# A change to a kernel

A Trainium2 kernel in Tile for eight cores. Each change is traced through the code before it is run; then its result is given, and at the end why.

## The inputs

From the reference program:

~~~python
kernel_name = 'mk_adj_resnorm_d1_adj_r2_c4870f'
_drawn_inputs = setup_float32
def setup_float32(seed: int=0):
    np.random.seed(seed)
    _w = jnp.asarray
    def _rec_inputs():
        import jax
        import jax.numpy as jnp
        _gk = jax.random.key(0)
        x = -0.001547 + 1.001 * jax.random.normal(jax.random.fold_in(_gk, 1), (1354, 64), jnp.float32)
        _w = (1.0 + jnp.arange(1354, dtype=jnp.float32)) ** (-0.5)
        _w = _w / _w.mean()
        _pij = jnp.clip(0.0118168 * _w[:, None] * _w[None, :], 0.0, 1.0)
        _a = jax.random.uniform(jax.random.fold_in(_gk, 2), (1354, 1354)) < _pij
        _a = jnp.logical_or(_a, jnp.eye(1354, dtype=bool))
        _af = _a.astype(jnp.float32)
        _af = _af * jax.random.uniform(jax.random.fold_in(_gk, 3), (1354, 1354), jnp.float32, 0.05, 1)
        adj = _af
        return (x, adj)
    x, adj = _rec_inputs()
    def _L0_gnn_setup():
        import jax, jax.numpy as jnp
        import numpy as np
        def _laplacian(A):
            d = jnp.sum(A, axis=-1)
            dinv = 1.0 / jnp.sqrt(d)
            return A * dinv[:, None] * dinv[None, :]
        def _poly(A, theta):
            t = jax.nn.sigmoid(theta)
            N = A.shape[-1]
            P = jnp.eye(N, dtype=A.dtype)
            seg = P
            for i in range(theta.shape[0]):
                seg = seg @ A
                P = P + seg * t[i]
            return P
        key = jax.random.key(0)
        k1, k2, k3, k4 = jax.random.split(key, 4)
        N, DIN, DOUT, K_CHEB = (2048, 64, 64, 2)
        return {'x': jax.random.normal(k1, (N, DIN), dtype=jnp.float32), 'A': jax.random.uniform(k2, (N, N), dtype=jnp.float32), 'theta': jax.random.normal(k3, (K_CHEB,), dtype=jnp.float32), 'W': jax.random.normal(k4, (DOUT, DIN), dtype=jnp.float32) / np.float32(np.sqrt(DIN)), 'b': jnp.zeros((DOUT,), dtype=jnp.float32), 'k': 4}
    _L0_gnn_all = _L0_gnn_setup()
    _L0_gnn_in = {k: v for k, v in _L0_gnn_all.items() if k in ('theta', 'W', 'b')}
    del _L0_gnn_all
    return {'x': x, 'adj': adj, 'L0_gnn_theta': _L0_gnn_in['theta'], 'L0_gnn_W': _L0_gnn_in['W'], 'L0_gnn_b': _L0_gnn_in['b']}
def setup_float32(seed=0):
    import zlib
    import numpy as np
    out = dict(_drawn_inputs(seed))
    spreads = {'L0_gnn_b': (0.0, 0.1)}
    factors = {'L0_gnn_theta': 64.0}
    for name, (base, spread) in spreads.items():
        noise = np.random.default_rng([zlib.crc32(name.encode()), seed]).standard_normal(out[name].shape)
        drawn = base * np.exp(spread * noise) if base else spread * noise
        out[name] = jnp.asarray(drawn.astype(out[name].dtype))
    for name, factor in factors.items():
        out[name] = (out[name] * factor).astype(out[name].dtype)
    return out
def setup_inputs():
    return {k: jnp.asarray(v).astype(jnp.bfloat16) for k, v in setup_float32(0).items()}
~~~

## The kernel

This version passes the check below.

~~~python
import numpy as np
import concourse.bass as bass
from concourse import mybir
BF = mybir.dt.bfloat16
F32 = mybir.dt.float32
ALU = mybir.AluOpType
ACTF = mybir.ActivationFunctionType
ET = mybir.EngineType
N = 1354
R = 176
NT = 11
NB = 11
HB = (80, 96)
HO = (0, 80)
def region(b, h):
    c, o = (b // 2, b % 2) if b < 6 else ((3, 0), (4, 0), (3, 1), (5, 0), (4, 1))[b - 6]
    return c, o * R + HO[h]
def col(t):
    return 2 * t if t < 5 else 2 * (t - 5) + 1
CH = [(0, 256), (256, 512), (512, 768), (768, 1024), (1024, 1280), (1280, N)]
def input_shard_spec():
    return {}
def kernel(tc, ins, outs):
    nc = tc.nc
    x, A, theta, W, bias, out = (
        ins["x"], ins["adj"], ins["L0_gnn_theta"], ins["L0_gnn_W"], ins["L0_gnn_b"], outs[0],
    )
    G8 = [list(range(8))]
    sync = mybir.DependencyInfo(mybir.DependencyClass.Sync, mybir.DependencyReason.DATA)
    tab = np.zeros((8, 128, 16), np.float32)
    for r in range(8):
        for m in range(16):
            tab[r, 16 * r + m, m] = 1.0
    tabd = nc.inline_tensor(tab.reshape(1024, 16), name="rank_rows")
    pid = nc.sync.partition_id()
    apid = nc.scalar.partition_id()
    with tc.sbuf_pool(name="sb", bufs=1) as sb, tc.psum_pool(name="ps", bufs=2) as pp, tc.psum_pool(name="pT", bufs=1) as pT:
        def ps(shape, dt=F32):
            return pp.tile(shape, dt, tag="ps", name="ps")
        def st(shape, dt, name):
            return sb.tile(shape, dt, name=name)
        Aa = st([128, NT, N], BF, "Aa")
        own = st([96, 2, 8 * R], BF, "own")
        ATf = st([128, NT * R + 32], BF, "ATf")
        Lf = st([128, NT * R + 32], BF, "Lf")
        AT = ATf[:, 0:NT * R].rearrange("p (t r) -> p t r", r=R)
        L = Lf[:, 0:NT * R].rearrange("p (t r) -> p t r", r=R)
        E = st([128, 16], F32, "E")
        Ed = st([128, 12, 16], F32, "Ed")
        junk = st([96, 2, N], BF, "junk")
        ident = st([128, 128], BF, "ident")
        idf = st([128, 128], F32, "idf")
        zz = st([128, 2 * R], BF, "zz")
        xj = st([128, 10, 64], BF, "xj")
        xl = st([74, 64], BF, "xl")
        xT = st([64, NB, 128], BF, "xT")
        cen = st([64, 64], BF, "cen")
        xW = st([128, NB, 64], BF, "xW")
        Wt = st([64, 64], BF, "Wt")
        WT = st([64, 64], BF, "WT")
        xo = st([96, 2, 64], BF, "xo")
        bb = st([96, 64], BF, "bb")
        xb = st([96, 2, 64], F32, "xb")
        xbm = st([96, 2], F32, "xbm")
        th = st([128, 2], BF, "th")
        tt = st([128, 2], F32, "tt")
        eps = st([96, 1], F32, "eps")
        warm = st([96, 1], F32, "warm")
        sg = [st([128, 2 * R], BF, f"sg{i}") for i in range(3)]
        Gh = [st([128, 2 * R + 32], BF, f"Gh{i}") for i in range(3)]
        xWh = st([128, 6, 64], BF, "xWh")
        xbc = st([96, 2, 64], F32, "xbc")
        sco = st([96, 2], F32, "sco")
        epb = st([96, 2], F32, "epb")
        W6 = (2 * R, 2 * R, 2 * R, 2 * R, 2 * R, R)
        Gt = [st([128, W6[i]], F32, f"G{i}") for i in range(6)]
        St = [st([128, W6[i] + 32], BF, f"S{i}") for i in range(6)]
        dk = st([128, 12], F32, "dk")
        sel = st([36, 12], BF, "sel")
        lk = st([128, 12], F32, "lk")
        rd = st([128, 12], F32, "rd")
        u0 = st([128, 12, 1], BF, "u0")
        yk = st([128, 12], F32, "yk")
        u1 = st([128, 12, 2], BF, "u1")
        yo = st([96, 2], F32, "yo")
        wo = st([96, 2], F32, "wo")
        res = st([96, 2, 64], BF, "res")
        every = st([88, 16, 64], BF, "every")
        dp = st([96, 2, 2], F32, "dp")
        dsum = st([96, 2], F32, "dsum")
        sdo = st([96, 2], F32, "sdo")
        sto = st([96, 2], F32, "sto")
        yt = st([96, 2], F32, "yt")
        co = st([96, 2], F32, "co")
        cj = st([128, 12], F32, "cj")
        e = st([128, 12], F32, "e")
        ic3 = st([128, 3, 12], BF, "ic3")
        icS = st([36, 128], BF, "icS")
        icT = st([36, 12, 128], BF, "icT")
        t8 = st([96, 2, 8], F32, "t8")
        top = st([96, 2, 15, 8], F32, "top")
        TT = st([128, 2, 3, 8, 32], F32, "TT")
        cand = st([128, 2, 3, 3, 8], F32, "cand")
        with tc.collective(replica_groups=G8, shared_outs=[dk[:], yk[:], cj[:], every[:]], sems=5) as cc, \
                tc.manual_schedule(engines={ET.PE, ET.Activation, ET.DVE, ET.SP, ET.Pool}):
            s_d, s_y, s_w, s_o, s_p = cc.sems
            nc.vector.memset(eps[:], 1e-5)
            nc.scalar.dma_start(out=th[:], in_=theta[:].partition_broadcast(128))
            nc.scalar.activation(warm[:], eps[:], ACTF.Sigmoid)
            def own_rows(dst, src, eng, pid, eng1, r1):
                v = src[0:1280, :].rearrange("(b m) j -> b m j", m=128)
                ra = nc.s_assert_within(pid * 16 + 1280 - ((pid + 3) >> 3) * 48, 0, 1344,
                                        skip_runtime_bounds_check_because="16 * rank + 1280, 48 less from rank 5 on")
                rb = nc.s_assert_within((pid & 3) * 16 + 1290, 0, 1348,
                                        skip_runtime_bounds_check_because="16 * (rank mod 4) + 1290")
                eng.dma_start(out=dst[0:80, 0], in_=v[0:5, bass.ds(pid * 16, 16), :])
                eng1.dma_start(out=dst[0:80, 1], in_=v[5:10, bass.ds(r1 * 16, 16), :])
                eng.dma_start(out=dst[80:90, 1], in_=src[bass.ds(ra, 10), :])
                eng.dma_start(out=dst[90:96, 1], in_=src[bass.ds(rb, 6), :])
            def load_rows(i, t0=0, t1=10, after=None):
                c0, c1 = CH[i]
                d = nc.sync.dma_start(out=Aa[:, t0:t1, c0:c1],
                                      in_=A[128 * t0:128 * t1, c0:c1].rearrange("(t p) j -> p t j", p=128))
                if after is not None:
                    tc.add_manual_dep(d.ins, after.ins.name, sync,
                                      reason="exchanges go ahead of the rows in the DMA queue")
            def load_last(i, after=None):
                c0, c1 = CH[i]
                d = nc.sync.dma_start(out=Aa[0:74, 10, c0:c1], in_=A[1280:N, c0:c1])
                if after is not None:
                    tc.add_manual_dep(d.ins, after.ins.name, sync,
                                      reason="exchanges go ahead of the rows in the DMA queue")
            own_rows(own[:, :, 0:N], A, nc.sync, pid, nc.scalar, apid)
            nc.sync.dma_start(out=xj[:], in_=x[0:1280, :].rearrange("(p b) f -> p b f", b=10))
            load_rows(0, 0, 7)
            nc.sync.dma_start(out=E[:], in_=tabd[bass.ds(pid * 128, 128), :])
            nc.gpsimd.memset(ident[:], 0.0)
            nc.gpsimd.affine_select(out=ident[:], in_=ident[:], compare_op=ALU.not_equal, fill=1.0, base=0,
                                    pattern=[[-1, 128]], channel_multiplier=1)
            nc.gpsimd.dma_start(out=xl[:], in_=x[1280:N, :])
            nc.gpsimd.dma_start(out=Wt[:], in_=W[:, :])
            nc.gpsimd.memset(cen[:], -1.0 / 64)
            nc.gpsimd.affine_select(out=cen[:], in_=cen[:], compare_op=ALU.not_equal, fill=1.0 - 1.0 / 64, base=0,
                                    pattern=[[-1, 64]], channel_multiplier=1)
            nc.gpsimd.memset(sel[:], 0.0)
            for z in range(3):
                nc.gpsimd.affine_select(out=sel[:], in_=sel[:], compare_op=ALU.not_equal, fill=1.0, base=-12 * z,
                                        pattern=[[-1, 12]], channel_multiplier=1)
            nc.vector.memset(zz[:], 0.0)
            nc.vector.memset(own[:, :, N:8 * R], 0.0)
            nc.vector.memset(Gt[4][:], 0.0)
            nc.vector.memset(Gt[5][:], 0.0)
            for i in range(6):
                nc.vector.memset(St[i][:, W6[i]:], 0.0)
            for i in range(3):
                nc.vector.memset(Gh[i][:, 2 * R:], 0.0)
            nc.vector.memset(xo[:], 0.0)
            nc.vector.memset(dp[:], 0.5)
            nc.vector.memset(ATf[:, NT * R:], 0.0)
            nc.vector.memset(Lf[:, NT * R:], 0.0)
            nc.vector.memset(top[:], 0.0)
            nc.vector.memset(t8[:], 0.0)
            nc.vector.tensor_copy(idf[:], ident[:])
            nc.scalar.activation(tt[:], th[:], ACTF.Sigmoid)
            nc.scalar.activation(warm[:], eps[:], ACTF.Abs_reciprocal_sqrt)
            Tf = [pT.tile([128, 512], F32, tag=f"T{i}", name="T") for i in range(6)]
            Tb = [v[:, 0:2 * R] for v in Tf]
            def pair(v):
                return v.rearrange("p (o r) -> p o r", r=R)
            def t_zero(c):
                nc.tensor.matmul(Tb[c][:], zz[:, 0:128], zz[:], start=True, stop=False, skip_group_check=True)
            for c in (0, 1, 2, 3, 4, 5, 0, 1, 2, 3, 4):
                t_zero(c)
            nc.gpsimd.dma_start(out=bb[:], in_=bias[:].partition_broadcast(96))
            gpid = nc.gpsimd.partition_id()
            def own_sum(h, k):
                m = HB[h]
                i = nc.vector.tensor_scalar(junk[0:m, h, 0:k], own[0:m, h, 0:k], 1.0, 0.0, ALU.mult, ALU.add,
                                            accum_out=dp[0:m, h, 0:1])
                nc.scalar.activation(junk[0:m, h, k:N], own[0:m, h, k:N], ACTF.Copy, accum_out=dp[0:m, h, 1:2])
                return i
            def own_t(h, pa, ts):
                m = HB[h]
                return [nc.tensor.transpose(pa[:, k, 0:m], own[0:m, h, 128 * t:128 * t + 128], ident[0:m, 0:m])
                        for k, t in enumerate(ts)]
            v0, v2, v3 = (Tb[c][:].bitcast(BF) for c in (0, 2, 3))
            pa0 = v3[:, 0:640].rearrange("p (t m) -> p t m", m=80)
            pa3 = v0[:, 0:240].rearrange("p (t m) -> p t m", m=80)
            pa2 = v0[:, 240:336].unsqueeze(1)
            px1 = v2[0:64, 0:256].rearrange("p (b n) -> p b n", n=128)
            pxl = v2[0:64, 256:330]
            own_sum(0, 900)
            own_t(0, pa0, range(8))
            own_t(0, pa3, range(8, 11))
            di = own_sum(1, 900)
            nc.vector.tensor_tensor(dsum[:], dp[:, :, 0], dp[:, :, 1], ALU.add)
            own_pat = "R (b s) f -> S (R s) (b f)"
            inc = cc.remote_dma_broadcast_einops(dk[:], dsum[:], remote_sem=s_d, repeat=own_pat, sizes={"s": 16, "b": 6})
            cc.wait_inc(s_d, inc, acquire=[dk[:]])
            pa1 = ps([128, 10, 96], BF)
            oi = own_t(1, pa1, range(10))
            own_t(1, pa2, [10])
            nc.vector.tensor_copy(AT[:, 8:, 0:80], pa3)
            nc.vector.tensor_copy(AT[:, 10, 80:R], pa2[:, 0, :])
            nc.vector.tensor_copy(AT[:, 0:8, 0:80], pa0)
            nc.scalar.copy(AT[:, 5:10, 80:R], pa1[:, 5:10])
            nc.vector.tensor_copy(AT[:, 0:5, 80:R], pa1[:, 0:5])
            load_rows(0, 7, 10, oi[4])
            load_last(0)
            load_rows(1, 0, 5)
            xTv = xT[:, 0:10, :].rearrange("d b p -> d (b p)").rearrange("d (p b) -> d b p", b=10)
            px0 = ps([64, 8, 128], BF)
            for b in range(8, 10):
                nc.tensor.transpose(px1[:, b - 8, :], xj[:, b, :], ident[:])
            nc.tensor.transpose(pxl, xl[:], ident[0:74, 0:74])
            nc.scalar.copy(xTv[:, 8:10], px1)
            nc.scalar.copy(xT[:, 10, 0:74], pxl)
            for b in range(8):
                nc.tensor.transpose(px0[:, b, :], xj[:, b, :], ident[:])
            t_zero(3)
            t_zero(2)
            def t_init(c):
                o, i = ((pair(Tb[c][:]), AT[:, 2 * c:2 * c + 2, :]) if c < 3 else
                        (pair(Tb[c][:]), AT[:, 6:9:2, :] if c == 3 else AT[:, 7:11:3, :]) if c < 5 else
                        (Tb[5][:, 0:R], AT[:, 9, :]))
                nc.scalar.activation(o, i, ACTF.Copy, scale=tt[:, 0:1])
            def t_diag(*bs):
                c, o = region(bs[0], 0)
                o += 16 * bs[0]
                k = col(bs[0])
                if len(bs) == 1:
                    v, d = Tb[c][:, o:o + 16], Ed[:, k, :]
                else:
                    v = Tf[c][:, o:o + 384].rearrange("p (o w) -> p o w", w=192)[:, :, 0:16]
                    d = Ed[:, k:col(bs[1]) + 1:col(bs[1]) - k, :]
                nc.vector.tensor_tensor(v, v, d, ALU.add)
            nc.scalar.activation(u0[:, :, 0], dk[:], ACTF.Abs_reciprocal_sqrt)
            nc.scalar.activation(sdo[:], dsum[:], ACTF.Abs_reciprocal_sqrt)
            nc.vector.reciprocal(rd[:], dk[:])
            nc.scalar.activation(lk[:], rd[:], ACTF.Copy, scale=tt[:, 1:2])
            def scale_rows(eng, t):
                k = slice(col(t), col(t) + 1)
                if eng is nc.scalar:
                    nc.scalar.activation(L[:, t, :], AT[:, t, :], ACTF.Copy, scale=lk[:, k])
                elif eng is nc.gpsimd:
                    eng.tensor_scalar(L[:, t, :], AT[:, t, :], lk[:, k], None, ALU.mult)
                elif t < 2:
                    return eng.tensor_scalar(L[:, t, :], AT[:, t, :], rd[:, k], tt[:, 1:2], ALU.mult, ALU.mult)
                else:
                    return eng.tensor_scalar(L[:, t, :], AT[:, t, :], lk[:, k], None, ALU.mult)
            li = [scale_rows(nc.vector, t) for t in (0, 1, 2, 3, 4, 6, 10)]
            scale_rows(nc.gpsimd, 9)
            scale_rows(nc.scalar, 5)
            def matvec(pv, m, v):
                for h in range(2):
                    for t in range(NT):
                        o = t * R + HO[h]
                        nc.tensor.matmul(pv[:, h], m[:, o:o + 128], v[:, col(t)],
                                         start=False, stop=(t == NT - 1), skip_group_check=True)
            py = Tb[5][:, R:R + 2].unsqueeze(2)
            matvec(py, ATf, u0)
            nc.scalar.copy(yo[:].unsqueeze(2), py[0:96])
            scale_rows(nc.scalar, 8)
            scale_rows(nc.scalar, 7)
            inc = cc.remote_dma_broadcast_einops(yk[:], yo[:], remote_sem=s_y, repeat=own_pat, sizes={"s": 16, "b": 6})
            cc.wait_inc(s_y, inc, acquire=[yk[:]])
            nc.gpsimd.tensor_tensor(Ed[:], E[:].unsqueeze(1).to_broadcast([128, 12, 16]),
                                    dk[:].unsqueeze(2).to_broadcast([128, 12, 16]), ALU.mult)
            nc.vector.tensor_copy(u1[:, :, 0], yk[:])
            nc.vector.tensor_tensor(u1[:, :, 1], yk[:], u1[:, :, 0], ALU.subtract)
            nc.vector.tensor_tensor(sdo[:], sdo[:], dsum[:], ALU.mult)
            nc.vector.tensor_scalar(sto[:], sdo[:], tt[0:96, 0:1], None, ALU.mult)
            for h in range(2):
                nc.vector.scalar_tensor_tensor(yt[:, h:h + 1], yo[:, h:h + 1], sto[:, h:h + 1], dsum[:, h:h + 1], ALU.mult, ALU.add)
            load_rows(1, 5, 10, li[0])
            load_last(1)
            load_rows(2, 0, 5)
            load_rows(2, 5, 10)
            load_last(2)
            def block(b, ts=range(NT), h=None):
                n = 128 if b < 10 else 74
                c, o = region(b, h or 0)
                i0, i1 = (0, R) if h is None else (HO[h], HO[h] + HB[h])
                for t in ts:
                    k = 128 if t < 10 else 74
                    nc.tensor.matmul(Tb[c][0:n, o:o + i1 - i0], Aa[0:k, t, 128 * b:128 * b + n], L[0:k, t, i0:i1],
                                     start=(b == 0 and t == 0), stop=(t == NT - 1), skip_group_check=True)
            block(0, (0,))
            pw = ps([64, 64])
            nc.tensor.matmul(pw[:], Wt[:], cen[:], start=True, stop=True, skip_group_check=True)
            nc.scalar.copy(WT[:], pw[:])
            block(0, (1, 5, 2, 3, 9, 4, 8, 6, 10, 7))
            t_init(1)
            nc.scalar.copy(xTv[:, 0:8], px0[:])
            t_init(2)
            block(1, range(4))
            pz = Tb[5][:, R + 8:R + 12].rearrange("p (h z) -> p h z", z=2)
            matvec(pz, Lf, u1)
            block(1, range(4, NT))
            t_diag(2, 3)
            nc.vector.tensor_reduce(wo[:], pz[0:96], mybir.AxisListType.X, ALU.add)
            for h in range(2):
                wi = nc.vector.scalar_tensor_tensor(wo[:, h:h + 1], wo[:, h:h + 1], sdo[:, h:h + 1], yt[:, h:h + 1],
                                               ALU.mult, ALU.add)
            ci = nc.scalar.activation(co[:], wo[:], ACTF.Abs_reciprocal_sqrt)
            inc = cc.remote_dma_broadcast_einops(cj[:], co[:], remote_sem=s_w, repeat=own_pat, sizes={"s": 16, "b": 6})
            own_rows(xo, x, nc.gpsimd, gpid, nc.gpsimd, gpid)
            cc.wait_inc(s_w, inc, acquire=[cj[:]])
            load_rows(3, 0, 5, wi)
            load_rows(3, 5, 10)
            load_last(3)
            load_rows(4, 0, 5)
            load_rows(4, 5, 10)
            load_last(4)
            load_rows(5)
            load_last(5)
            t_init(3)
            t_init(4)
            t_diag(4)
            t_diag(5)
            nc.vector.scalar_tensor_tensor(pair(Tb[0][:]), AT[:, 0:2, :], tt[:, 0:1], pair(Tb[0][:]), ALU.mult, ALU.add)
            t_diag(0, 1)
            block(2)
            block(3)
            nc.vector.reciprocal(e[:], cj[:])
            nc.vector.tensor_scalar(e[:], e[:], -0.5, None, ALU.mult)
            nc.vector.tensor_copy(ic3[:, 0], e[:])
            nc.vector.tensor_copy(ic3[:, 2], e[:])
            nc.vector.tensor_tensor(ic3[:, 1], e[:], ic3[:, 0], ALU.subtract)
            t_init(5)
            for b in (6, 7, 8, 10, 9):
                t_diag(b)
            def xw(g):
                bs = range(0, 6) if g == 0 else range(6, NB)
                px = ps([128, 6, 64], F32)
                for b in bs:
                    n = 128 if b < 10 else 74
                    nc.tensor.matmul(px[0:n, b - bs[0], :], xT[:, b, 0:n], WT[:], start=True, stop=True,
                                     skip_group_check=True)
                if g == 0:
                    nc.scalar.activation(xWh[:], px[:], ACTF.Copy, scale=0.5)
                else:
                    nc.scalar.copy(xW[:, 6:10, :], px[:, 0:4])
                    nc.scalar.copy(xW[0:74, 10, :], px[0:74, 4])
            def icvec():
                pi = ps([36, 128], BF)
                nc.tensor.transpose(pi[:], ic3[:].rearrange("p z c -> p (z c)"), ident[:])
                nc.scalar.copy(icS[:], pi[:])
            def evac(b, h=None):
                c, o = region(b, h or 0)
                n = 128 if b < 10 else 74
                w = R if h is None else HB[h]
                nc.scalar.activation(Gt[c][0:n, o:o + w], Tb[c][0:n, o:o + w], ACTF.Copy, scale=cj[0:n, col(b):col(b) + 1])
            F, Z = 1, 0
            def to_rows(dst, b, h):
                c, o = region(b, h)
                n = 128 if b < 10 else 74
                nc.tensor.transpose(dst, Gt[c][0:n, o:o + HB[h]], idf[0:n, 0:n])
            def squares(c):
                for h in range(2):
                    nc.vector.transpose(TT[:, h, :, 2 * c:2 * c + 2, :].rearrange("p c k b -> p k c b"),
                                        pair(Gt[c][:])[:, :, HO[h]:HO[h] + 96].rearrange("p k (c b) -> p k c b", b=32))
            def square(b, hs=(1, 0)):
                for h in hs:
                    c, o = region(b, h)
                    nc.vector.transpose(TT[:, h, :, b, :], Gt[c][:, o:o + 96].rearrange("p (c b) -> p c b", b=32))
            def square_max(p, hs=(1, 0), ks=range(3)):
                k0, k1 = ((0, 4), (4, 6), (6, 8))[p]
                for k in ks:
                    for h in hs:
                        nc.vector.max(cand[:, h, k, p, :], TT[:, h, k, k0:k1, :].rearrange("p k b -> p (k b)"))
            def gather_max():
                P, V, C = nc.gpsimd.tensor_copy, nc.vector.tensor_copy, nc.scalar.copy
                for k, cps in enumerate(((P, P, P, P), (C, C, P, P), (V, V, V, C))):
                    for q in range(4):
                        cps[q](top[32 * k:32 * k + 32, :, 3 * q:3 * q + 3, :], cand[32 * q:32 * q + 32, :, k])
            def centre_own(part):
                p = nc.gpsimd
                if part == 0:
                    p.tensor_tensor(sco[:], wo[:], co[:], ALU.mult)
                    p.tensor_scalar(epb[:], wo[:], 1e-5, None, ALU.mult)
                elif part == 1:
                    p.tensor_tensor(xb[:], xo[:], bb[:].unsqueeze(1).to_broadcast([96, 2, 64]), ALU.add)
                else:
                    p.tensor_scalar(xbm[:], xbm[:], 1.0 / 64, None, ALU.mult)
                    p.tensor_tensor(xb[:], xb[:], xbm[:].unsqueeze(2).to_broadcast([96, 2, 64]), ALU.subtract)
                    p.tensor_tensor(xbc[:], xb[:], sco[:].unsqueeze(2).to_broadcast([96, 2, 64]), ALU.mult)
            def keep_warm(k):
                for c in range(k):
                    nc.tensor.matmul(Tb[c % 4][:], zz[:, 0:128], zz[:], start=False, stop=False, skip_group_check=True)
            def icmask(k0, k1):
                nc.gpsimd.tensor_tensor(icT[:, k0:k1], icS[:].unsqueeze(1).to_broadcast([36, k1 - k0, 128]),
                                        sel[:, k0:k1].unsqueeze(2).to_broadcast([36, k1 - k0, 128]), ALU.mult)
            for b in range(4):
                evac(b)
            block(4)
            xw(0)
            squares(0)
            squares(1)
            square_max(0)
            nc.scalar.copy(Gh[0][:, 0:2 * R], Gt[0][:])
            nc.scalar.copy(Gh[1][:, 0:2 * R], Gt[1][:])
            block(5)
            evac(4)
            evac(5)
            icvec()
            xw(1)
            centre_own(0)
            icmask(0, 9)
            centre_own(1)
            squares(2)
            square_max(1)
            block(6)
            evac(6)
            nc.scalar.copy(Gh[2][:, 0:2 * R], Gt[2][:])
            square(6)
            block(7)
            evac(7)
            square(7)
            square_max(2)
            pr = [None, None]
            def aggregate(b, src, xs, h, last, first=False):
                n = 128 if b < 10 else 74
                c, o = region(b, h)
                m = 128 if h == 0 or src is Gh else HB[h]
                nc.tensor.matmul(pr[h][0:m, :], src[c][0:n, o:o + m], xs[0:n, b, :],
                                 start=first, stop=last, skip_group_check=True)
            def early(h):
                m = HB[h]
                for b in range(6):
                    aggregate(b, Gh, xWh, h, False, b == 0)
            def pm_rows(h):
                n = 128
                c, o = region(8, h)
                v = Tf[h][0:HB[h], 2 * R:2 * R + 128]
                nc.tensor.matmul(v, Gt[c][0:n, o:o + HB[h]], idf[:], start=False, stop=True, is_transpose=True,
                                 skip_group_check=True)
                return v
            def top_last(h):
                nc.vector.max(top[0:HB[h], h, 12, :], pm[h])
            def top_rows(h):
                nc.vector.max(top[0:HB[h], h, 13, :], pn[h][0:HB[h], :])
            def top_final(h):
                nc.vector.max(t8[0:HB[h], h, :], top[0:HB[h], h].rearrange("p c e -> p (c e)"))
            pm, pn = [None, None], [None, None]
            block(8, h=F)
            evac(8, F)
            block(9, h=F)
            evac(9, F)
            block(10, range(0, 3), h=F)
            pm[F] = pm_rows(F)
            top_last(F)
            block(10, range(3, NT), h=F)
            evac(10, F)
            gather_max()
            icmask(9, 12)
            pn[F] = ps([96, 202])
            block(8, range(0, 5), h=Z)
            to_rows(pn[F][0:HB[F], 0:128], 9, F)
            block(8, range(5, NT), h=Z)
            evac(8, Z)
            to_rows(pn[F][0:HB[F], 128:202], 10, F)
            nc.vector.tensor_reduce(xbm[:], xb[:], mybir.AxisListType.X, ALU.add)
            centre_own(2)
            top_rows(F)
            top_final(F)
            block(9, h=Z)
            evac(9, Z)
            pm[Z] = pm_rows(Z)
            th3 = st([96, 2, 36], BF, "th3")
            thT = st([36, R], BF, "thT")
            pt = [None, None]
            sq = st([96, 2, 64], F32, "sq")
            vs = st([96, 2], F32, "vs")
            rs = st([96, 2], F32, "rs")
            def threshold(h, between=None):
                m = HB[h]
                nc.vector.tensor_tensor(th3[0:m, h, 0:24], t8[0:m, h, 3:4].to_broadcast([m, 24]),
                                        t8[0:m, h, 4:5].to_broadcast([m, 24]), ALU.add)
                if between is not None:
                    between()
                nc.vector.scalar_tensor_tensor(th3[0:m, h, 24:36], t8[0:m, h, 3:4].to_broadcast([m, 12]), t8[0:m, h, 4:5],
                                               th3[0:m, h, 0:12], ALU.add, ALU.subtract)
            def threshold_row(h):
                pt[h] = Tf[2][0:36, 2 * R:2 * R + HB[h]] if h == F else prz[0:36, 64:64 + HB[h]]
                nc.tensor.matmul(pt[h], th3[0:HB[h], h, :], ident[0:HB[h], 0:HB[h]], start=False, stop=True,
                                 skip_group_check=True)
            def threshold_copy(h):
                nc.scalar.copy(thT[:, HO[h]:HO[h] + HB[h]], pt[h][:, 0:HB[h]])
            def compare(h, bs):
                for b in bs:
                    c, o = region(b, h)
                    n = 128 if b < 10 else 74
                    nc.tensor.matmul(Tb[c][0:n, o:o + HB[h]], icT[:, col(b), 0:n], thT[:, HO[h]:HO[h] + HB[h]],
                                     start=False, stop=True, skip_group_check=True)
            def half(v, c, h):
                if c < 5:
                    return pair(v[c][:, 0:2 * R])[:, :, HO[h]:HO[h] + HB[h]]
                return v[c][:, HO[h]:HO[h] + HB[h]]
            def direct(c, h):
                nc.vector.scalar_tensor_tensor(half(St, c, h), half(Tb, c, h), 0.0, half(Gt, c, h), ALU.is_ge, ALU.mult)
            def sign(c, h):
                nc.scalar.activation(half(sg, c, h), half(Tb, c, h), ACTF.Sign)
            def signed(eng, c, h):
                eng.tensor_tensor(half(St, c, h), half(sg, c, h), half(Gh, c, h), ALU.mult)
            def own_part(h):
                m = HB[h]
                nc.tensor.matmul(pr[h], idf[0:m, :], xbc[0:m, h, :], start=False, stop=False, skip_group_check=True)
            def late(h, bs, last=True):
                for b in bs:
                    aggregate(b, St, xWh if b < 6 else xW, h, last and b == bs[-1])
            def normalise(h):
                m = HB[h]
                nc.scalar.activation(sq[0:m, h, :], pr[h][0:m], ACTF.Square, accum_out=vs[0:m, h:h + 1])
                nc.scalar.activation(rs[0:m, h:h + 1], vs[0:m, h:h + 1], ACTF.Abs_reciprocal_sqrt, bias=epb[0:m, h:h + 1],
                                     scale=1.0 / 64)
                if h == F:
                    nc.vector.tensor_scalar(res[0:m, h, :], pr[h][0:m], rs[0:m, h:h + 1], None, ALU.mult)
                else:
                    nc.scalar.activation(res[0:m, h, :], pr[h][0:m], ACTF.Copy, scale=rs[0:m, h:h + 1])
            block(10, h=Z)
            evac(10, Z)
            def spare_rows(b, c):
                n = 128 if b < 10 else 74
                g, o = region(b, Z)
                v = Tf[c][0:HB[Z], 2 * R:2 * R + n]
                nc.tensor.matmul(v, Gt[g][0:n, o:o + HB[Z]], idf[0:n, 0:n], start=False, stop=True, is_transpose=True,
                                 skip_group_check=True)
                nc.vector.max(top[0:HB[Z], Z, b + 4, :], v)
            threshold(F, lambda: top_last(Z))
            spare_rows(9, 5)
            pr[F] = ps([128, 64])
            early(F)
            threshold_row(F)
            threshold_copy(F)
            spare_rows(10, 4)
            top_final(Z)
            prz = ps([128, 144])
            pr[Z] = prz[:, 0:64]
            early(Z)
            compare(F, (6, 8, 0, 1, 2, 3, 9, 4, 5, 7, 10))
            sign(0, F)
            signed(nc.gpsimd, 0, F)
            sign(1, F)
            signed(nc.gpsimd, 1, F)
            sign(2, F)
            own_part(F)
            threshold(Z)
            direct(3, F)
            threshold_row(Z)
            threshold_copy(Z)
            direct(5, F)
            direct(4, F)
            signed(nc.vector, 2, F)
            late(F, (6, 8, 9), False)
            compare(Z, (6, 8, 0, 1, 7, 10, 2, 3, 9, 4, 5))
            own_part(Z)
            sign(0, Z)
            signed(nc.gpsimd, 0, Z)
            direct(3, Z)
            sign(1, Z)
            sign(2, Z)
            direct(4, Z)
            direct(5, Z)
            signed(nc.vector, 1, Z)
            signed(nc.vector, 2, Z)
            late(F, (7, 10, 4, 5, 0, 1, 2, 3))
            normalise(F)
            late(Z, (6, 8, 7, 10, 9, 0, 1, 2, 3, 4, 5))
            normalise(Z)
            incs = [None, None]
            for h in (F, Z):
                m = HB[h]
                incs[h] = cc.remote_dma_broadcast_einops(every[40 * h:40 * h + m // 2], res[0:m, h, :], remote_sem=(s_o, s_p)[h],
                                                         repeat="R (b s) f -> S (b R) s f", sizes={"s": 16, "b": m // 16})
            ov = out[0:1344, :].rearrange("(p r) f -> p (r f)", r=16)
            ev = every[:].rearrange("p s f -> p (s f)")
            cc.wait_inc(s_p, incs[1], acquire=[every[40:88]])
            nc.sync.dma_start(out=ov[40:84], in_=ev[40:84])
            nc.gpsimd.dma_start(out=out[1344:N, :].rearrange("r f -> (r f)").unsqueeze(0), in_=ev[84:85, 0:640])
            cc.wait_inc(s_o, incs[0], acquire=[every[0:40]])
            nc.sync.dma_start(out=ov[0:40], in_=ev[0:40])
~~~

## The check

Each version is built for the chip and then run in the instruction-level simulator with its race detector on. The run must end, and the outputs must be finite and agree with the reference within bounds. A version can fail by a data race, a semaphore race, a deadlock, NaN or inf, wrong values, a read of memory that it has not written, or a refusal by the build. The simulator fills memory that was never written with NaN and refuses most reads of bytes that still belong to an earlier tile. Tile gives a tile its slot at its first write; tiles of one tag take their slots in the order in which the code first writes them, while other ready work may be reordered; a deadlock over slots is found when the kernel is built.

## Change 1, to the kernel above

~~~diff
--- before.py
+++ after.py
@@ -7,16 +7,16 @@
 ACTF = mybir.ActivationFunctionType
 ET = mybir.EngineType
 N = 1354
-R = 176
+R = 170
 NT = 11
 NB = 11
-HB = (80, 96)
+HB = (80, 90)
 HO = (0, 80)
 def region(b, h):
     c, o = (b // 2, b % 2) if b < 6 else ((3, 0), (4, 0), (3, 1), (5, 0), (4, 1))[b - 6]
     return c, o * R + HO[h]
 def col(t):
-    return 2 * t if t < 5 else 2 * (t - 5) + 1
+    return 10 if t == 10 else 2 * t if t < 5 else 2 * (t - 5) + 1
 CH = [(0, 256), (256, 512), (512, 768), (768, 1024), (1024, 1280), (1280, N)]
 def input_shard_spec():
     return {}
@@ -27,11 +27,14 @@
     )
     G8 = [list(range(8))]
     sync = mybir.DependencyInfo(mybir.DependencyClass.Sync, mybir.DependencyReason.DATA)
-    tab = np.zeros((8, 128, 16), np.float32)
+    tab = np.zeros((8, 128, 26), np.float32)
     for r in range(8):
         for m in range(16):
             tab[r, 16 * r + m, m] = 1.0
-    tabd = nc.inline_tensor(tab.reshape(1024, 16), name="rank_rows")
+        for m in range(min(10, 74 - 10 * r)):
+            tab[r, 10 * r + m, 16 + m] = 1.0
+    tabd = nc.inline_tensor(tab.reshape(1024, 26), name="rank_rows")
+    oned = nc.inline_tensor(np.ones((48, 1), np.float32), name="ones")
     pid = nc.sync.partition_id()
     apid = nc.scalar.partition_id()
     with tc.sbuf_pool(name="sb", bufs=1) as sb, tc.psum_pool(name="ps", bufs=2) as pp, tc.psum_pool(name="pT", bufs=1) as pT:
@@ -40,13 +43,13 @@
         def st(shape, dt, name):
             return sb.tile(shape, dt, name=name)
         Aa = st([128, NT, N], BF, "Aa")
-        own = st([96, 2, 8 * R], BF, "own")
-        ATf = st([128, NT * R + 32], BF, "ATf")
-        Lf = st([128, NT * R + 32], BF, "Lf")
+        own = st([96, 2, 128 * NT], BF, "own")
+        ATf = st([128, NT * R + 48], BF, "ATf")
+        Lf = st([128, NT * R + 48], BF, "Lf")
         AT = ATf[:, 0:NT * R].rearrange("p (t r) -> p t r", r=R)
         L = Lf[:, 0:NT * R].rearrange("p (t r) -> p t r", r=R)
-        E = st([128, 16], F32, "E")
-        Ed = st([128, 12, 16], F32, "Ed")
+        E = st([128, 26], F32, "E")
+        Ed = st([128, 11, 16], F32, "Ed")
         junk = st([96, 2, N], BF, "junk")
         ident = st([128, 128], BF, "ident")
         idf = st([128, 128], F32, "idf")
@@ -67,41 +70,42 @@
         eps = st([96, 1], F32, "eps")
         warm = st([96, 1], F32, "warm")
         sg = [st([128, 2 * R], BF, f"sg{i}") for i in range(3)]
-        Gh = [st([128, 2 * R + 32], BF, f"Gh{i}") for i in range(3)]
+        Gh = [st([128, 2 * R + 48], BF, f"Gh{i}") for i in range(3)]
         xWh = st([128, 6, 64], BF, "xWh")
         xbc = st([96, 2, 64], F32, "xbc")
         sco = st([96, 2], F32, "sco")
         epb = st([96, 2], F32, "epb")
         W6 = (2 * R, 2 * R, 2 * R, 2 * R, 2 * R, R)
-        Gt = [st([128, W6[i]], F32, f"G{i}") for i in range(6)]
-        St = [st([128, W6[i] + 32], BF, f"S{i}") for i in range(6)]
-        dk = st([128, 12], F32, "dk")
-        sel = st([36, 12], BF, "sel")
-        lk = st([128, 12], F32, "lk")
-        rd = st([128, 12], F32, "rd")
-        u0 = st([128, 12, 1], BF, "u0")
-        yk = st([128, 12], F32, "yk")
-        u1 = st([128, 12, 2], BF, "u1")
+        Gt = [st([128, W6[i] + 80], F32, f"G{i}") for i in range(6)]
+        St = [st([128, W6[i] + 48], BF, f"S{i}") for i in range(6)]
+        dk = st([128, 11], F32, "dk")
+        sel = st([33, 11], BF, "sel")
+        lk = st([128, 11], F32, "lk")
+        rd = st([128, 11], F32, "rd")
+        u0 = st([128, 11, 1], BF, "u0")
+        yk = st([128, 11], F32, "yk")
+        u1 = st([128, 11, 2], BF, "u1")
         yo = st([96, 2], F32, "yo")
         wo = st([96, 2], F32, "wo")
         res = st([96, 2, 64], BF, "res")
-        every = st([88, 16, 64], BF, "every")
+        every = st([80, 16, 64], BF, "every")
+        every10 = st([8, 10, 64], BF, "every10")
         dp = st([96, 2, 2], F32, "dp")
         dsum = st([96, 2], F32, "dsum")
         sdo = st([96, 2], F32, "sdo")
         sto = st([96, 2], F32, "sto")
         yt = st([96, 2], F32, "yt")
         co = st([96, 2], F32, "co")
-        cj = st([128, 12], F32, "cj")
-        e = st([128, 12], F32, "e")
-        ic3 = st([128, 3, 12], BF, "ic3")
-        icS = st([36, 128], BF, "icS")
-        icT = st([36, 12, 128], BF, "icT")
+        cj = st([128, 11], F32, "cj")
+        e = st([128, 11], F32, "e")
+        ic3 = st([128, 3, 11], BF, "ic3")
+        icS = st([33, 128], BF, "icS")
+        icT = st([33, 11, 128], BF, "icT")
         t8 = st([96, 2, 8], F32, "t8")
         top = st([96, 2, 15, 8], F32, "top")
         TT = st([128, 2, 3, 8, 32], F32, "TT")
         cand = st([128, 2, 3, 3, 8], F32, "cand")
-        with tc.collective(replica_groups=G8, shared_outs=[dk[:], yk[:], cj[:], every[:]], sems=5) as cc, \
+        with tc.collective(replica_groups=G8, shared_outs=[dk[:], yk[:], cj[:], every[:], every10[:]], sems=5) as cc, \
                 tc.manual_schedule(engines={ET.PE, ET.Activation, ET.DVE, ET.SP, ET.Pool}):
             s_d, s_y, s_w, s_o, s_p = cc.sems
             nc.vector.memset(eps[:], 1e-5)
@@ -109,14 +113,13 @@
             nc.scalar.activation(warm[:], eps[:], ACTF.Sigmoid)
             def own_rows(dst, src, eng, pid, eng1, r1):
                 v = src[0:1280, :].rearrange("(b m) j -> b m j", m=128)
-                ra = nc.s_assert_within(pid * 16 + 1280 - ((pid + 3) >> 3) * 48, 0, 1344,
-                                        skip_runtime_bounds_check_because="16 * rank + 1280, 48 less from rank 5 on")
-                rb = nc.s_assert_within((pid & 3) * 16 + 1290, 0, 1348,
-                                        skip_runtime_bounds_check_because="16 * (rank mod 4) + 1290")
+                ra = nc.s_assert_within(pid * 10 + 1280, 0, 1350)
+                rb = nc.s_assert_within(pid * 10 + 1284 - ((pid + 1) >> 3) * 70, 0, 1348,
+                                        skip_runtime_bounds_check_because="10 * rank + 1284, 70 less on rank 7")
                 eng.dma_start(out=dst[0:80, 0], in_=v[0:5, bass.ds(pid * 16, 16), :])
                 eng1.dma_start(out=dst[0:80, 1], in_=v[5:10, bass.ds(r1 * 16, 16), :])
-                eng.dma_start(out=dst[80:90, 1], in_=src[bass.ds(ra, 10), :])
-                eng.dma_start(out=dst[90:96, 1], in_=src[bass.ds(rb, 6), :])
+                eng.dma_start(out=dst[80:84, 1], in_=src[bass.ds(ra, 4), :])
+                eng.dma_start(out=dst[84:90, 1], in_=src[bass.ds(rb, 6), :])
             def load_rows(i, t0=0, t1=10, after=None):
                 c0, c1 = CH[i]
                 d = nc.sync.dma_start(out=Aa[:, t0:t1, c0:c1],
@@ -137,6 +140,9 @@
             nc.gpsimd.memset(ident[:], 0.0)
             nc.gpsimd.affine_select(out=ident[:], in_=ident[:], compare_op=ALU.not_equal, fill=1.0, base=0,
                                     pattern=[[-1, 128]], channel_multiplier=1)
+            nc.gpsimd.memset(yk[64:128, 10:11], 0.0)
+            nc.gpsimd.memset(cj[64:128, 10:11], 1.0)
+            nc.gpsimd.dma_start(out=dk[80:128, 10:11], in_=oned[:, :])
             nc.gpsimd.dma_start(out=xl[:], in_=x[1280:N, :])
             nc.gpsimd.dma_start(out=Wt[:], in_=W[:, :])
             nc.gpsimd.memset(cen[:], -1.0 / 64)
@@ -144,10 +150,12 @@
                                     pattern=[[-1, 64]], channel_multiplier=1)
             nc.gpsimd.memset(sel[:], 0.0)
             for z in range(3):
-                nc.gpsimd.affine_select(out=sel[:], in_=sel[:], compare_op=ALU.not_equal, fill=1.0, base=-12 * z,
-                                        pattern=[[-1, 12]], channel_multiplier=1)
+                nc.gpsimd.affine_select(out=sel[:], in_=sel[:], compare_op=ALU.not_equal, fill=1.0, base=-11 * z,
+                                        pattern=[[-1, 11]], channel_multiplier=1)
             nc.vector.memset(zz[:], 0.0)
-            nc.vector.memset(own[:, :, N:8 * R], 0.0)
+            nc.vector.memset(own[:, :, N:], 0.0)
+            for i in range(4):
+                nc.vector.memset(Gt[i][:, W6[i]:], 0.0)
             nc.vector.memset(Gt[4][:], 0.0)
             nc.vector.memset(Gt[5][:], 0.0)
             for i in range(6):
@@ -186,7 +194,7 @@
             v0, v2, v3 = (Tb[c][:].bitcast(BF) for c in (0, 2, 3))
             pa0 = v3[:, 0:640].rearrange("p (t m) -> p t m", m=80)
             pa3 = v0[:, 0:240].rearrange("p (t m) -> p t m", m=80)
-            pa2 = v0[:, 240:336].unsqueeze(1)
+            pa2 = v0[:, 240:330].unsqueeze(1)
             px1 = v2[0:64, 0:256].rearrange("p (b n) -> p b n", n=128)
             pxl = v2[0:64, 256:330]
             own_sum(0, 900)
@@ -194,10 +202,14 @@
             own_t(0, pa3, range(8, 11))
             di = own_sum(1, 900)
             nc.vector.tensor_tensor(dsum[:], dp[:, :, 0], dp[:, :, 1], ALU.add)
-            own_pat = "R (b s) f -> S (R s) (b f)"
-            inc = cc.remote_dma_broadcast_einops(dk[:], dsum[:], remote_sem=s_d, repeat=own_pat, sizes={"s": 16, "b": 6})
+            def share_rows(dst, src, sem):
+                inc = cc.remote_dma_broadcast_einops(dst[:, 0:10], src[0:80, :], remote_sem=sem,
+                                                     repeat="R (b s) f -> S (R s) (b f)", sizes={"s": 16, "b": 5})
+                return inc + cc.remote_dma_broadcast_einops(dst[0:80, 10:11], src[80:90, 1:2], remote_sem=sem,
+                                                            repeat="R s f -> S (R s) f", sizes={"s": 10})
+            inc = share_rows(dk, dsum, s_d)
             cc.wait_inc(s_d, inc, acquire=[dk[:]])
-            pa1 = ps([128, 10, 96], BF)
+            pa1 = ps([128, 10, 90], BF)
             oi = own_t(1, pa1, range(10))
             own_t(1, pa2, [10])
             nc.vector.tensor_copy(AT[:, 8:, 0:80], pa3)
@@ -229,9 +241,10 @@
                 o += 16 * bs[0]
                 k = col(bs[0])
                 if len(bs) == 1:
-                    v, d = Tb[c][:, o:o + 16], Ed[:, k, :]
+                    w = 16 if bs[0] < 10 else 10
+                    v, d = Tb[c][:, o:o + w], Ed[:, k, 0:w]
                 else:
-                    v = Tf[c][:, o:o + 384].rearrange("p (o w) -> p o w", w=192)[:, :, 0:16]
+                    v = Tf[c][:, o:o + 2 * (R + 16)].rearrange("p (o w) -> p o w", w=R + 16)[:, :, 0:16]
                     d = Ed[:, k:col(bs[1]) + 1:col(bs[1]) - k, :]
                 nc.vector.tensor_tensor(v, v, d, ALU.add)
             nc.scalar.activation(u0[:, :, 0], dk[:], ACTF.Abs_reciprocal_sqrt)
@@ -262,10 +275,11 @@
             nc.scalar.copy(yo[:].unsqueeze(2), py[0:96])
             scale_rows(nc.scalar, 8)
             scale_rows(nc.scalar, 7)
-            inc = cc.remote_dma_broadcast_einops(yk[:], yo[:], remote_sem=s_y, repeat=own_pat, sizes={"s": 16, "b": 6})
+            inc = share_rows(yk, yo, s_y)
             cc.wait_inc(s_y, inc, acquire=[yk[:]])
-            nc.gpsimd.tensor_tensor(Ed[:], E[:].unsqueeze(1).to_broadcast([128, 12, 16]),
-                                    dk[:].unsqueeze(2).to_broadcast([128, 12, 16]), ALU.mult)
+            nc.gpsimd.tensor_tensor(Ed[:, 0:10], E[:, 0:16].unsqueeze(1).to_broadcast([128, 10, 16]),
+                                    dk[:, 0:10].unsqueeze(2).to_broadcast([128, 10, 16]), ALU.mult)
+            nc.gpsimd.tensor_tensor(Ed[:, 10, 0:10], E[:, 16:26], dk[:, 10:11].to_broadcast([128, 10]), ALU.mult)
             nc.vector.tensor_copy(u1[:, :, 0], yk[:])
             nc.vector.tensor_tensor(u1[:, :, 1], yk[:], u1[:, :, 0], ALU.subtract)
             nc.vector.tensor_tensor(sdo[:], sdo[:], dsum[:], ALU.mult)
@@ -303,7 +317,7 @@
                 wi = nc.vector.scalar_tensor_tensor(wo[:, h:h + 1], wo[:, h:h + 1], sdo[:, h:h + 1], yt[:, h:h + 1],
                                                ALU.mult, ALU.add)
             ci = nc.scalar.activation(co[:], wo[:], ACTF.Abs_reciprocal_sqrt)
-            inc = cc.remote_dma_broadcast_einops(cj[:], co[:], remote_sem=s_w, repeat=own_pat, sizes={"s": 16, "b": 6})
+            inc = share_rows(cj, co, s_w)
             own_rows(xo, x, nc.gpsimd, gpid, nc.gpsimd, gpid)
             cc.wait_inc(s_w, inc, acquire=[cj[:]])
             load_rows(3, 0, 5, wi)
@@ -343,7 +357,7 @@
                     nc.scalar.copy(xW[:, 6:10, :], px[:, 0:4])
                     nc.scalar.copy(xW[0:74, 10, :], px[0:74, 4])
             def icvec():
-                pi = ps([36, 128], BF)
+                pi = ps([33, 128], BF)
                 nc.tensor.transpose(pi[:], ic3[:].rearrange("p z c -> p (z c)"), ident[:])
                 nc.scalar.copy(icS[:], pi[:])
             def evac(b, h=None):
@@ -359,7 +373,7 @@
             def squares(c):
                 for h in range(2):
                     nc.vector.transpose(TT[:, h, :, 2 * c:2 * c + 2, :].rearrange("p c k b -> p k c b"),
-                                        pair(Gt[c][:])[:, :, HO[h]:HO[h] + 96].rearrange("p k (c b) -> p k c b", b=32))
+                                        pair(Gt[c][:, HO[h]:HO[h] + 2 * R])[:, :, 0:96].rearrange("p k (c b) -> p k c b", b=32))
             def square(b, hs=(1, 0)):
                 for h in hs:
                     c, o = region(b, h)
@@ -389,8 +403,8 @@
                 for c in range(k):
                     nc.tensor.matmul(Tb[c % 4][:], zz[:, 0:128], zz[:], start=False, stop=False, skip_group_check=True)
             def icmask(k0, k1):
-                nc.gpsimd.tensor_tensor(icT[:, k0:k1], icS[:].unsqueeze(1).to_broadcast([36, k1 - k0, 128]),
-                                        sel[:, k0:k1].unsqueeze(2).to_broadcast([36, k1 - k0, 128]), ALU.mult)
+                nc.gpsimd.tensor_tensor(icT[:, k0:k1], icS[:].unsqueeze(1).to_broadcast([33, k1 - k0, 128]),
+                                        sel[:, k0:k1].unsqueeze(2).to_broadcast([33, k1 - k0, 128]), ALU.mult)
             for b in range(4):
                 evac(b)
             block(4)
@@ -398,8 +412,8 @@
             squares(0)
             squares(1)
             square_max(0)
-            nc.scalar.copy(Gh[0][:, 0:2 * R], Gt[0][:])
-            nc.scalar.copy(Gh[1][:, 0:2 * R], Gt[1][:])
+            nc.scalar.copy(Gh[0][:, 0:2 * R], Gt[0][:, 0:2 * R])
+            nc.scalar.copy(Gh[1][:, 0:2 * R], Gt[1][:, 0:2 * R])
             block(5)
             evac(4)
             evac(5)
@@ -412,7 +426,7 @@
             square_max(1)
             block(6)
             evac(6)
-            nc.scalar.copy(Gh[2][:, 0:2 * R], Gt[2][:])
+            nc.scalar.copy(Gh[2][:, 0:2 * R], Gt[2][:, 0:2 * R])
             square(6)
             block(7)
             evac(7)
@@ -453,7 +467,7 @@
             block(10, range(3, NT), h=F)
             evac(10, F)
             gather_max()
-            icmask(9, 12)
+            icmask(9, 11)
             pn[F] = ps([96, 202])
             block(8, range(0, 5), h=Z)
             to_rows(pn[F][0:HB[F], 0:128], 9, F)
@@ -467,22 +481,22 @@
             block(9, h=Z)
             evac(9, Z)
             pm[Z] = pm_rows(Z)
-            th3 = st([96, 2, 36], BF, "th3")
-            thT = st([36, R], BF, "thT")
+            th3 = st([96, 2, 33], BF, "th3")
+            thT = st([33, R], BF, "thT")
             pt = [None, None]
             sq = st([96, 2, 64], F32, "sq")
             vs = st([96, 2], F32, "vs")
             rs = st([96, 2], F32, "rs")
             def threshold(h, between=None):
                 m = HB[h]
-                nc.vector.tensor_tensor(th3[0:m, h, 0:24], t8[0:m, h, 3:4].to_broadcast([m, 24]),
-                                        t8[0:m, h, 4:5].to_broadcast([m, 24]), ALU.add)
+                nc.vector.tensor_tensor(th3[0:m, h, 0:22], t8[0:m, h, 3:4].to_broadcast([m, 22]),
+                                        t8[0:m, h, 4:5].to_broadcast([m, 22]), ALU.add)
                 if between is not None:
                     between()
-                nc.vector.scalar_tensor_tensor(th3[0:m, h, 24:36], t8[0:m, h, 3:4].to_broadcast([m, 12]), t8[0:m, h, 4:5],
-                                               th3[0:m, h, 0:12], ALU.add, ALU.subtract)
+                nc.vector.scalar_tensor_tensor(th3[0:m, h, 22:33], t8[0:m, h, 3:4].to_broadcast([m, 11]), t8[0:m, h, 4:5],
+                                               th3[0:m, h, 0:11], ALU.add, ALU.subtract)
             def threshold_row(h):
-                pt[h] = Tf[2][0:36, 2 * R:2 * R + HB[h]] if h == F else prz[0:36, 64:64 + HB[h]]
+                pt[h] = Tf[2][0:33, 2 * R:2 * R + HB[h]] if h == F else prz[0:33, 64:64 + HB[h]]
                 nc.tensor.matmul(pt[h], th3[0:HB[h], h, :], ident[0:HB[h], 0:HB[h]], start=False, stop=True,
                                  skip_group_check=True)
             def threshold_copy(h):
@@ -570,13 +584,17 @@
             normalise(Z)
             incs = [None, None]
             for h in (F, Z):
-                m = HB[h]
-                incs[h] = cc.remote_dma_broadcast_einops(every[40 * h:40 * h + m // 2], res[0:m, h, :], remote_sem=(s_o, s_p)[h],
-                                                         repeat="R (b s) f -> S (b R) s f", sizes={"s": 16, "b": m // 16})
-            ov = out[0:1344, :].rearrange("(p r) f -> p (r f)", r=16)
+                incs[h] = cc.remote_dma_broadcast_einops(every[40 * h:40 * h + 40], res[0:80, h, :], remote_sem=(s_o, s_p)[h],
+                                                         repeat="R (b s) f -> S (b R) s f", sizes={"s": 16, "b": 5})
+                if h == 1:
+                    incs[h] += cc.remote_dma_broadcast_einops(every10[:], res[80:90, h, :], remote_sem=s_p,
+                                                              repeat="R s f -> S R s f", sizes={"s": 10})
+            ov = out[0:1280, :].rearrange("(p r) f -> p (r f)", r=16)
             ev = every[:].rearrange("p s f -> p (s f)")
-            cc.wait_inc(s_p, incs[1], acquire=[every[40:88]])
-            nc.sync.dma_start(out=ov[40:84], in_=ev[40:84])
-            nc.gpsimd.dma_start(out=out[1344:N, :].rearrange("r f -> (r f)").unsqueeze(0), in_=ev[84:85, 0:640])
+            ev10 = every10[:].rearrange("p s f -> p (s f)")
+            cc.wait_inc(s_p, incs[1], acquire=[every[40:80], every10[:]])
+            nc.sync.dma_start(out=ov[40:80], in_=ev[40:80])
+            nc.gpsimd.dma_start(out=out[1280:1350, :].rearrange("(p r) f -> p (r f)", r=10), in_=ev10[0:7])
+            nc.gpsimd.dma_start(out=out[1350:N, :].rearrange("r f -> (r f)").unsqueeze(0), in_=ev10[7:8, 0:256])
             cc.wait_inc(s_o, incs[0], acquire=[every[0:40]])
             nc.sync.dma_start(out=ov[0:40], in_=ev[0:40])
~~~

### Trace

1. Hunks in order.
 - `R` 176→170, `HB` (80, 96)→(80, 90), `col(10)` 11→10.
 - `tab`/`E` 26 columns; new constant `oned`.
 - `own` 128*NT wide; tails of `ATf`, `Lf`, `Gh`, `St` 32→48; `Gt` gains 80 columns.
 - The 12-column tables become 11; 36-row operands become 33; `every` 80 rows, new `every10`.
 - `own_rows`: new `ra`, `rb`, 4+6 rows.
 - New Pool memsets of `yk`, `cj`, a DMA into `dk[80:128, 10:11]`, new `Gt[0..3]` tail memsets.
 - `share_rows`: two broadcasts on each of `s_d`, `s_y`, `s_w`.
 - `t_diag`, `Ed`, `squares`, the `Gh` copies, `icmask`, `threshold` resized.
 - Output: `every`/`every10`, stores of 80 + 7 + 1 row groups.

2. `own_rows`. Rank 0: `ra` = 1280 (4 rows), `rb` = 1284 (6 rows). Rank 6: 1340 and 1344, ending at 1350. Rank 7: `ra` = 1350, ending at 1354 = N; `rb` = 70 + 1284 - 70 = 1284, six duplicate rows. All are inside the source. Rank 7 therefore owns four true rows in slots 80..83, matching `min(10, 74 - 10 * r)` = 4.

3. `share_rows`. The first send maps slot 16b+s, half f, to row 16R+s, column 2b+f, b<5; `col` gives 2t and 2(t-5)+1, in agreement. The second puts slots 80..89 of half 1 at rows 10R+s of column 10, 80 rows. Rows 80..127 of `dk` column 10 come from `oned`, disjoint from the remote rows. The wait takes the sum of both increments, so a part of the two cannot satisfy it.

4. Do the local memsets of `yk[64:128, 10:11]` and `cj[64:128, 10:11]` race with the remote writes to rows 64..79? A peer sends `yk` only after its `s_d` wait, which needs this core's `dk` send, placed after the memset in the code. How the collective orders its ready signals against those local writes is not printed. This stays a risk without a proven failure.

5. Spare slots. `dp` is preset to 0.5, so `dsum` in slots 80..95 of half 0 and 90..95 of half 1 is 1.0. Matvec windows there read real or zero columns; `yt` is at least `dsum` for nonnegative data, so `co` is finite. Column 10 of `yk` and `cj` is filled beyond row 80 by 0.0 and 1.0, so `icvec`'s full transpose has finite input.

6. PSUM. `pa1` is 10*90*2 = 1800 bytes, inside a 2 KiB bank; its runs start at multiples of 180 bytes with even length, which suits the paired 2-byte transpose writes. `pa0` 640, `pa3` 240 and `pa2` ending at 330 fit in the 680 bf16 columns. Spare columns begin at 340; `pm_rows` ends at 468 and `threshold_row` at 430, both under 512. Their bits: the Trainium skill's PSUM page says a first matmul clears the bits of the whole bank, and `t_zero` uses `start=True`, so those never-written columns are overwritten by the later `start=False` writes.

7. Matmul windows. `ATf`: 10*170 + 80 + 128 = 1908, width 1918, tail zeroed. `Gh`: 170 + 80 + 128 = 378, width 388, tail zeroed. `St` with a 128 window is used only for half 0, at most 298. These close.

8. `t_diag`. Pair (2,3): block 2 starts at 32, block 3 at 170 + 48 = 218, a distance of 186 = R + 16. Block 10: 170 + 160 = 330, ten columns, ending at 340. `Ed[:, 10, 0:10]` is written from `E[:, 16:26]`. Rows and diagonal agree.

9. `squares(c)` for c = 0, 1, 2: `Gt[c][:, HO[h]:HO[h] + 2 * R]` is paired at pitch 170 and cut to 96. Half 0 reads 0..95 and 170..265; half 1 reads 80..175 and 250..345. Columns 170..175 belong to the second block of the pair, evacuated before `squares`; 340..345 belong to the new tail memset. Every byte read is written.

10. `square(b)` was not changed: `Gt[c][:, o:o + 96]`. With the old R, half 1 read 80..175, exactly its own 96 columns. With HB[1] = 90, it reads six columns past R. Block 6: `region(6, 1)` = (3, 80), so `Gt[3][:, 80:176]`, of which 170..175 lie outside region (3, 0). Who writes those six columns first?
 - `evac(6)` writes `Gt[3][:, 0:170]`.
 - Region (3, 1) belongs to block 8, columns 170..339. Its evacuations `evac(8, F)` (250..339) and `evac(8, Z)` (170..249) stand later, after `square(7)` and `square_max(2)`.
 - The new loop `nc.vector.memset(Gt[i][:, W6[i]:], 0.0)` for i = 3 covers 340..419 only.
 - Full memsets exist for `Gt[4]` and `Gt[5]` only; `evac(0..5)` touch `Gt[0..2]`.
 So nothing has written columns 170..175 of `Gt[3]` at `square(6)`. `Gt` tiles have separate names in a pool with `bufs=1`, so no alias supplies data.

11. Can the order save it? The engines are under `manual_schedule`. `evac(8, Z)` stands on ACT after the ACT copies of `gather_max()`, which consume `cand` from `square_max(2)`; and `square(6)` is traced before the writer, so no dependence makes it wait for that writer.

12. Where does the garbage go? Window columns 90..95 fall in the third 32-column block and land on rows 26..31 of each 32-row block in `TT[:, 1, 2, 6, :]`. `square_max(2)` reads `TT[:, 1, 2, 6:8]` over all 128 rows, so NaN reaches `cand`, then `top` rows 90..95 of half 1. `top_final(F)` and `threshold(F)` use rows 0:90, so outputs would not be touched. The read itself remains an access to never-written SBUF, which the check counts as a failure.

13. `square(7)`: `region(7, 1)` = (4, 80), reading `Gt[4][:, 80:176]`; `Gt[4]` is fully zeroed, so that twin access is covered. The contrast isolates block 6.

14. Outputs. `every` takes 40 rows per half, `every10` eight rows; stores write 0..1279, 1280..1349 from `ev10[0:7]`, and 1350..1353 from 256 elements of row 7. Complete. `sel` with base -11z on 33 rows, and `th3` split 22 + 11, agree. Growth of SBUF is about 3 KiB per partition, mainly `Gt` and `every10`.

15. Weighing: the ordering of the `yk`/`cj` memsets is a possibility only. The read of `Gt[3][:, 170:176]` by `square(6, h=1)` is certain on every schedule and every core. The forecast is a stop at that vector transpose for reading unwritten memory; NaN reported on the way is the other way it could be labelled.

Verdict before the run: it reads memory that it has not written, or goes out of bounds (chance of passing: 6 in 100).

### Result

The version read memory that it had not written, or went out of bounds.

~~~text
concourse.bass_interp.WorkerFailure: Worker process crashed during simulation: 1 (exit code 1), 2 (exit code 1), 3 (exit code 1), 4 (exit code 1), 5 (exit code 1), 7 (exit code 1), 8 (exit code 1)
Worker 1 raised RuntimeError: Attempt to read data for sbuf tensor G3_145 (id: 44) accessed memory that's partially uninitialized
(The other workers' errors are in this exception's `raised`, and on stderr.)
~~~

## Trying a fix

Step 10 found this fault: the message names `G3_145`, the tile `Gt[3]`, and `square(6)` reads its columns 80..175 for half 1 while 170..175 are unwritten. The patch must write those six columns beforehand; steps 9 and 13 clear the sibling reads.

~~~diff
--- before.py
+++ after.py
@@ -157,4 +157,5 @@
             for i in range(4):
                 nc.vector.memset(Gt[i][:, W6[i]:], 0.0)
+            nc.vector.memset(Gt[3][:, R:HO[1] + 96], 0.0)
             nc.vector.memset(Gt[4][:], 0.0)
             nc.vector.memset(Gt[5][:], 0.0)
~~~

`evac(6)` writes columns 0..169 and the new memset 170..175, so the transpose of 80..175 reads only written bytes. The zeros reach only `top` rows 90..95, which `top_final(F)` leaves out, and `evac(8, Z)` overwrites the columns before half Z of block 8 is used. No tile grows. The remaining risk is a second fault that the first one hid: a race between the remote rows and the `yk` or `cj` memsets, or wrong values later on. Chance of passing: 77 in 100.

The patched version passed the check.

The run confirms that 170..175 of `Gt[3]` were the only unwritten bytes the check met; the patched version was not run on a chip. The patch gives up no part of the change, but it only quiets the check: the program's results are as before, since the unwritten values ended in rows 90..95, which nothing uses. The memset had no run with a different placement, and no other place needs mending by the code.

## Why change 1 failed

The rule is the check's own: a vector transpose's read of bytes that nothing has written is refused, whether or not its result is used. Before the change `R` was 176 and half 1 was 96 wide, so `evac(6)` wrote the whole window. The Trainium skill's VectorE page describes partitions as independent lanes, and the transpose moves data only inside 32-by-32 blocks, so by the code only the checker objects.

The trace in hindsight. Step 10 decided it, by setting the unchanged window of `square(6)` against the new pitch and looking for an earlier writer. Step 13's contrast holds as well, and step 12's path to rows 90..95 recounts correctly.

Step 4 left open whether the local memsets of `yk` and `cj` race with the remote writes. The patched version keeps both memsets and passes, which settles that doubt for the simulator and not for the chip.

To carry over. When a region's pitch or width shrinks, recheck each read with a fixed block width, such as a window of 96 for 32-by-32 transposes: find who has written the columns past the region's new end before that read.
